# A change to a kernel

A Trainium2 kernel in raw Bass. Each change is traced through the code before it is run; then its result is given, and at the end why.

## The kernel

This version passes the check below. Parts that the changes do not touch are left out, as marked.

~~~python
from contextlib import ExitStack
import concourse.bass as bass
from concourse import mybir
ALU = mybir.AluOpType
ACT = mybir.ActivationFunctionType
AX = mybir.AxisListType
F32 = mybir.dt.float32
BF16 = mybir.dt.bfloat16
U8 = mybir.dt.uint8
MASKED = -1.0e30
LN_EPS = 1e-5
WINDOW = 64
QK_SCALE = 8.0
def has(k, count):
    return not isinstance(k, int) or 0 <= k < count
def need(eng, sem, value):
    if not isinstance(value, int) or value > 0:
        eng.wait_ge(sem, value)
def sweep(eng, body, first, last, steady, pairs):
    for k in range(first, steady):
        body(k, k % 2, k // 2)
    with eng.Fori(0, pairs) as p:
        for i in (steady, steady + 1):
            body(p * 2 + i, i % 2, p + i // 2)
    for k in range(steady + 2 * pairs, last + 1):
        body(k, k % 2, k // 2)
class Core:
    def __init__(self, nc, ctx, B, T, D, M):
        self.nc, self.sems = nc, []
        self.B, self.T, self.D, self.M = B, T, D, M
        self.x = self.sb(ctx, "x_all", [T, B, D])
        self.y = self.sb(ctx, "y_all", [T, B, D])
        self.hT = self.sb(ctx, "hT_all", [D, B, T])
        self.kT1 = self.sb(ctx, "kT1_all", [D, B, M])
        self.v1 = self.sb(ctx, "v1_all", [M, B, D])
        self.eye = self.sb(ctx, "eye", [128, 128])
        self.half = self.sb(ctx, "half", [128, 32])
        self.st = self.sb(ctx, "st_all", [T, B, 6])
        self.mv = self.sb(ctx, "mv_all", [T, B, 2])
        self.rs = self.sb(ctx, "rs_all", [T, B])
        self.bank = [ctx.enter_context(nc.psum_tensor(f"bank{i}", [128, 512], F32)) for i in range(8)]
    def sb(self, ctx, name, shape, dt=F32):
        return ctx.enter_context(self.nc.sbuf_tensor(name, shape, dt))
    def sem(self, name):
        self.sems.append(self.nc.alloc_semaphore(name=name))
        return self.sems[-1]
    def end_stage(self, ctx):
        self.nc.clear_and_free_semaphores(self.sems)
        self.sems = []
        self.nc.all_engine_barrier()
        ctx.close()
def on_rows(vector, rows):
    return bass.AP(vector.tensor, vector.offset, [[0, rows], *vector.ap])
def cross_attention_0(core, dram):
    nc, B, T, D, M = core.nc, core.B, core.T, core.D, core.M
    DK = 64
    H = dram["WqT0"].shape[1] // DK
    C = H // 2
    G = 4
    NG = H // G
    E = DK + 1
    SCALE = float(DK) ** 0.5
    x, y, hT, eye = core.x, core.y, core.hT, core.eye
    pj, ps, pt, pv = core.bank[0:2], core.bank[2:4], core.bank[4:6], core.bank[6:8]
    ctx = ExitStack()
    def sb(name, shape, dt=F32):
        return core.sb(ctx, "a_" + name, shape, dt)
    def sem(name):
        return core.sem("a_" + name)
    wq = sb("wq", [D, C, 128])
    wk = sb("wk", [D, C, 128])
    wv = sb("wv", [D, H * DK])
    wo = sb("wo", [128, C, D])
    bo = sb("bo", [T, D])
    wk1 = sb("wk1", [D, D])
    wv1 = sb("wv1", [D, D])
    bk1 = sb("bk1", [D, 1])
# ... lines 78 to 86 stand in the diff
    o = sb("o", [T, 2, H, DK])
    oT = sb("oT", [128, C, T])
    top = sb("top", [T, NG, G])
    rec = sb("rec", [T, 2, G])
    st = sb("st", [T, B, 6])
    mv = sb("mv", [T, B, 2])
    rs = sb("rs", [T, B])
    st1 = sb("st1", [T, 6])
    mv1 = sb("mv1", [T, 2])
    ve1 = sb("ve1", [T, 1])
    rs1 = sb("rs1", [T, 1])
    seen = sb("seen", [T, 2])
    x_loaded = sem("x_loaded")
    w_loaded = sem("w_loaded")
    unit_loaded = [sem("unit_loaded0"), sem("unit_loaded1")]
    filled = sem("filled")
    stats = sem("stats")
    varied = sem("varied")
    rooted = sem("rooted")
    normed = sem("normed")
    h_turned = sem("h_turned")
    hT_out = sem("hT_out")
# ... lines 109 to 115 stand in the diff
    s_gated = sem("s_gated")
    s_masked = sem("s_masked")
    s_topped = sem("s_topped")
    s_shifted = sem("s_shifted")
# ... lines 120 to 130 stand in the diff
        return k + 1, g + 2 - NG, 1 - par, hk + par
    with nc.Block() as block:
        @block.sync
        def _(sp):
            sp.dma_start(x[:, :, :], dram["x"].rearrange("b t d -> t b d")).then_inc(x_loaded, 16)
            sp.dma_start(eye[:, :], dram["eye"]).then_inc(x_loaded, 16)
            sp.dma_start(wk[:, :, :], dram["WkT0"].rearrange("d (c n) -> d c n", c=C)).then_inc(w_loaded, 16)
# ... lines 138 to 147 stand in the diff
            sp.dma_start(wv1[:, :], dram["Wv1"]).then_inc(w_loaded, 16)
            sp.dma_start(bk1[:, :], dram["bk1"].rearrange("(d a) -> d a", a=1)).then_inc(w_loaded, 16)
            sp.dma_start(bv1[:, :], on_rows(dram["bv1"], M)).then_inc(w_loaded, 16)
            sp.dma_start(wo[:, :, :], dram["WoT0"].rearrange("(c n) d -> n c d", c=C)).then_inc(w_loaded, 16)
            sp.dma_start(bo[:, :], on_rows(dram["bo0"], T)).then_inc(w_loaded, 16)
            load(1, 1, 0)
            sweep(sp, load, 2, B - 1, 2, (B - 2) // 2)
# ... lines 155 to 163 stand in the diff
            pool.wait_ge(w_loaded, 16 * NW)
# ... lines 165 to 173 stand in the diff
            for i in range(B // 4):
# ... lines 175 to 198 stand in the diff
                                                 ACT.Copy).then_inc(v_out, 1)
                    if has(k, B):
# ... lines 201 to 210 stand in the diff
            dve.wait_ge(x_loaded, 32)
            for b in range(B):
                nc.vector.bn_stats(st[:, b, :], x[:, b, :]).then_inc(stats, 1)
            for b in range(B):
                dve.wait_ge(stats, b + 1)
                nc.vector.bn_aggr(mv[:, b, :], st[:, b, :]).then_inc(stats, 1)
            dve.wait_ge(stats, 2 * B)
            nc.vector.tensor_scalar(mv[:, :, 1], mv[:, :, 1], LN_EPS, None, ALU.add).then_inc(varied, 1)
            dve.wait_ge(rooted, 1)
            for b in range(B):
                nc.vector.tensor_scalar(y[:, b, :], x[:, b, :], mv[:, b, 0:1], rs[:, b:b + 1],
                                        ALU.subtract, ALU.mult).then_inc(normed, 1)
            dve.wait_ge(w_loaded, 16 * NW)
            dve.wait_ge(bo_added, 1)
# ... lines 225 to 246 stand in the diff
                        if g_ == 0:
                            need(dve, o_turned, b_ * 2 - 2)
# ... lines 249 to 284 stand in the diff
            for b in range(B):
                if b % 4 == 0:
                    need(pe, hT_out, b // 4 - 1)
                pe.wait_ge(normed, b + 1)
                t = nc.tensor.transpose(pj[b // 4 % 2][:, b % 4 * T:b % 4 * T + T], y[:, b, :], eye[:, :])
                if b % 4 == 3:
# ... lines 291 to 364 stand in the diff
    nc, B, T, D = core.nc, core.B, core.T, core.D
    hT, pj = core.hT, core.bank[0:2]
    turned, out = core.sem(name + "_turned"), core.sem(name + "_out")
    lo, hi = slice(0, D // 2), slice(D // 2, D)
    def on_tensor(pe):
        for b in range(B):
            if b % 4 == 0:
                need(pe, out, b // 4 - 1)
            if made is not None:
                pe.wait_ge(made, b + 1)
            t = nc.tensor.transpose(pj[b // 4 % 2][:, b % 4 * T:b % 4 * T + T], src[:, b, :], core.eye[:, :])
            if b % 4 == 3:
                t.then_inc(turned, 1)
    def on_scalar(act):
        for i in range(B // 4):
            act.wait_ge(turned, i + 1)
            bank = pj[i % 2][:, :].rearrange("d (b t) -> d b t", t=T)
            if shifted:
                nc.scalar.activation(hT[lo, 4 * i:4 * i + 4, :], bank[lo, :, :], ACT.Copy)
                nc.scalar.activation(hT[hi, 4 * i:4 * i + 4, 1:T], bank[hi, :, 0:T - 1], ACT.Copy).then_inc(out, 1)
            else:
                nc.scalar.activation(hT[:, 4 * i:4 * i + 4, :], bank, ACT.Copy).then_inc(out, 1)
    return on_tensor, on_scalar, out
def local_attention(core, dram, layer):
    nc, B, T, D = core.nc, core.B, core.T, core.D
    DH = 64
    F = dram["wqkv"].shape[2] // 3
    H = F // DH
    C = H // 2
    G, NG = 4, H // 4
    E = DH + 1
    y, hT, eye = core.y, core.hT, core.eye
    b_oT, b_v, b_o, b_q, b_k, b_p = (core.bank[i] for i in (0, 1, 2, 3, 4, 7))
    b_s = core.bank[5:7]
    ctx = ExitStack()
    def sb(name, shape, dt=F32):
        return core.sb(ctx, f"b{layer}_{name}", shape, dt)
    def sem(name):
        return core.sem(f"b{layer}_{name}")
    w = sb("w", [D, 3 * F])
    wo = sb("wo", [128, C, D])
    cos = sb("cos", [T, 2, DH])
    sin = sb("sin", [T, 2, DH])
    gain = sb("gain", [T, 2, DH])
    ta = sb("ta", [T, 2, DH])
    tb = sb("tb", [T, 2, DH])
    far = sb("far", [T, T])
    farb = sb("farb", [T, G, T], BF16)
    eyeb = sb("eyeb", [T, T], BF16)
    hs = sb("hs", [D, 2, T])
    raw = sb("raw", [T, 2, 2, H, DH])
    sq = sb("sq", [T, 2, H, DH])
    ss = sb("ss", [T, 2, 2, H])
    ri = sb("ri", [T, 2, 2, H])
    rot = sb("rot", [T, 2, 2, H, DH])
    tmp = sb("tmp", [T, 2, H, DH])
    v = sb("v", [T, 2, H, E])
    qT = sb("qT", [128, C, T])
    kz = sb("kz", [128, C, 2, T])
    p = sb("p", [T, NG, G, T])
    pT = sb("pT", [T, NG, G, T])
    top = sb("top", [T, NG, G])
    rec = sb("rec", [T, NG, G])
    o = sb("o", [T, 2, H, DH])
    oT = sb("oT", [128, C, T])
    loaded = sem("loaded")
    filled = sem("filled")
# ... lines 432 to 435 left out
    q_full, k_full, v_full = sem("q_full"), sem("k_full"), sem("v_full")
    qk_out, v_out = sem("qk_out"), sem("v_out")
# ... lines 438 to 441 left out
    s_full, s_topped, s_shifted, p_made = sem("s_full"), sem("s_topped"), sem("s_shifted"), sem("p_made")
    p_turned, pT_out = sem("p_turned"), sem("pT_out")
    o_full, o_summed, o_out = sem("o_full"), sem("o_summed"), sem("o_out")
    o_turned, oT_out = sem("o_turned"), sem("oT_out")
    out_full, y_made = sem("out_full"), sem("y_made")
    NL = 6
    STEPS = dict(first=-1, last=B + 1, steady=3, pairs=(B - 6) // 2)
    with nc.Block() as block:
        @block.sync
        def _(sp):
            sp.dma_start(w[:, :], dram["wqkv"][layer, :, :]).then_inc(loaded, 16)
            sp.dma_start(cos[:, :, :], dram["cos"]).then_inc(loaded, 16)
            sp.dma_start(sin[:, :, :], dram["sin"]).then_inc(loaded, 16)
            sp.dma_start(gain[:, :, :], on_rows(dram["qk_gain"][layer, :, :], T)).then_inc(loaded, 16)
            sp.dma_start(far[:, :], dram["far"]).then_inc(loaded, 16)
            sp.dma_start(wo[:, :, :], dram["wo"][layer, :, :].rearrange("(c n) d -> n c d", c=C)).then_inc(loaded, 16)
        @block.gpsimd
        def _(pool):
            nc.gpsimd.memset(hT[D // 2:D, :, 0:1], 0.0).then_inc(filled, 1)
            pool.wait_ge(filled, 1)
            nc.gpsimd.memset(v[:, :, :, DH:E], 1.0).then_inc(filled, 1)
            nc.gpsimd.memset(kz[:, :, :, :], 0.0).then_inc(filled, 1)
            pool.wait_ge(tables, 3)
            def body(k, par, hk):
# ... lines 466 to 468 left out
                for i in range(2):
                    pool.wait_ge(qk_out, n * 2 + (i + 1))
                    need(pool, both_made, k * 2 + (i + 1))
                    for r in range(2):
                        at, of = slice(32 * r, 32 * r + 32), slice(32 - 32 * r, 64 - 32 * r)
                        m = nc.gpsimd.tensor_tensor(tmp[:, i, :, at], raw[:, other, i, :, of],
                                                    tb[:, i, at].unsqueeze(1).to_broadcast([T, H, 32]), ALU.mult)
                    m.then_inc(sin_made, 1)
                    if i == 0:
                        pool.wait_ge(bounded, n + 1)
                        nc.gpsimd.tensor_tensor(ri[:, other, :, :], ss[:, other, :, :],
                                                core.half[:, 0:2 * H].rearrange("t (i h) -> t i h", i=2),
                                                ALU.pow).then_inc(rooted, 1)
                    pool.wait_ge(cos_made, n * 2 + (i + 1))
                    pool.wait_ge(sin_made, n * 2 + (i + 1))
                    nc.gpsimd.tensor_tensor(rot[:, other, i, :, :], rot[:, other, i, :, :], tmp[:, i, :, :],
                                            ALU.add).then_inc(both_made, 1)
                    pool.wait_ge(both_made, n * 2 + (i + 1))
                    pool.wait_ge(rooted, n + 1)
                    nc.gpsimd.tensor_tensor(rot[:, other, i, :, :], rot[:, other, i, :, :],
                                            ri[:, other, i, :].unsqueeze(2).to_broadcast([T, H, DH]),
                                            ALU.mult).then_inc(rot_made, 1)
            sweep(pool, body, **STEPS)
        @block.scalar
        def _(act):
            act.wait_ge(filled, 3)
            turn_act(act)
            def body(k, par, hk):
                n, other = k + 1, 1 - par
                if has(n, B):
                    for i, (bank, full) in enumerate(((b_q, q_full), (b_k, k_full))):
# ... lines 500 to 502 left out
                        nc.scalar.activation(raw[:, other, i, :, :].rearrange("t h d -> t (h d)"), bank[:, :],
                                             ACT.Copy).then_inc(qk_out, 1)
# ... lines 505 to 507 left out
                for g in range(NG):
                    if has(k - 1, B):
                        act.wait_ge(p_turned, (k - 1) * NG + (g + 1))
                        need(act, o_full, (k - 2) * NG + (g + 1) if not isinstance(k, int) or k >= 2 else 0)
                        nc.scalar.activation(pT[:, g, :, :].rearrange("t h q -> t (h q)"), b_p[:, :],
                                             ACT.Copy).then_inc(pT_out, 1)
                    if g == 0 and has(k, B):
                        act.wait_ge(k_turned, k + 1)
                        for r in range(2):
                            rows = slice(64 * r, 64 * r + 64)
                            nc.scalar.activation(kz[rows, :, r, :], b_k[rows, :].rearrange("a (c t) -> a c t", t=T),
                                                 ACT.Copy).then_inc(kz_out, 1)
                for g in range(NG):
                    if has(k, B):
                        act.wait_ge(s_shifted, k * NG + (g + 1))
                        nc.scalar.activation(p[:, g, :, :], p[:, g, :, :], ACT.Exp).then_inc(p_made, 1)
                if has(n, B):
                    act.wait_ge(v_full, n + 1)
                    need(act, o_full, k * NG)
                    nc.scalar.activation(v[:, other, :, 0:DH], b_v[:, :].rearrange("t (h d) -> t h d", d=DH),
                                         ACT.Copy).then_inc(v_out, 1)
            sweep(act, body, **STEPS)
        @block.vector
        def _(dve):
            dve.wait_ge(loaded, 16 * NL)
            nc.vector.tensor_tensor(ta[:, :, :], cos[:, :, :], gain[:, :, :], ALU.mult).then_inc(tables, 1)
            for r in range(2):
                at, of = slice(32 * r, 32 * r + 32), slice(32 - 32 * r, 64 - 32 * r)
                nc.vector.tensor_tensor(tb[:, :, at], sin[:, :, at], gain[:, :, of], ALU.mult).then_inc(tables, 1)
            for i in range(G):
                nc.vector.tensor_copy(farb[:, i, :], far[:, :]).then_inc(farb_made, 1)
            nc.vector.tensor_copy(eyeb[:, :], eye[:, :]).then_inc(farb_made, 1)
            dve.wait_ge(tables, 3)
            dve.wait_ge(hT_out, B // 4)
            def stage(n, place):
                need(dve, v_full, n - 1)
                nc.vector.tensor_scalar(hs[:, place, :], hT[:, n, :], 1.0, None, ALU.mult).then_inc(h_staged, 1)
            stage(0, 0)
            def body(k, par, hk):
                n, other = k + 1, 1 - par
                if has(k, B):
                    dve.wait_ge(q_turned, k + 1)
                    nc.vector.tensor_copy(qT[:, :, :].rearrange("a c t -> a (c t)"), b_q[:, :]).then_inc(qT_out, 1)
                if has(k - 2, B):
                    dve.wait_ge(o_turned, k - 1)
                    nc.vector.tensor_copy(oT[:, :, :].rearrange("a c t -> a (c t)"), b_oT[:, :]).then_inc(oT_out, 1)
                if has(n, B):
                    for i in range(2):
                        dve.wait_ge(qk_out, n * 2 + (i + 1))
                        need(dve, q_turned if i == 0 else k_turned, n - 2 if not isinstance(k, int) or k > 1 else 0)
                        nc.vector.tensor_tensor(rot[:, other, i, :, :], raw[:, other, i, :, :],
                                                ta[:, i, :].unsqueeze(1).to_broadcast([T, H, DH]),
                                                ALU.mult).then_inc(cos_made, 1)
                    dve.wait_ge(squared, n + 1)
                    need(dve, rooted, n - 1)
                    nc.vector.tensor_reduce(ss[:, other, :, :], sq[:, :, :, :], AX.X, ALU.add).then_inc(summed, 1)
                    dve.wait_ge(summed, n + 1)
                    nc.vector.tensor_scalar(ss[:, other, :, :], ss[:, other, :, :], 1e-24, None, ALU.max).then_inc(bounded, 1)
                for g in range(NG):
                    if has(k, B):
                        dve.wait_ge(s_full, k * NG + (g + 1))
                        s = b_s[g][:, :].rearrange("t (h m) -> t h m", m=T)
                        nc.vector.tensor_reduce(top[:, g, :], s, AX.X, ALU.max).then_inc(s_topped, 1)
                        dve.wait_ge(s_topped, k * NG + (g + 1))
                        need(dve, p_turned, (k - 1) * NG + (g + 1))
                        nc.vector.tensor_tensor(p[:, g, :, :], s, top[:, g, :].unsqueeze(2).to_broadcast([T, G, T]),
                                                ALU.subtract).then_inc(s_shifted, 1)
                    if has(k - 1, B):
                        dve.wait_ge(o_full, (k - 1) * NG + (g + 1))
                        if g == 0:
                            need(dve, o_turned, k - 2)
                        src = b_o[:, 0:G * E].rearrange("t (h e) -> t h e", e=E)
                        nc.vector.reciprocal(rec[:, g, :], src[:, :, DH]).then_inc(o_summed, 1)
                        dve.wait_ge(o_summed, (k - 1) * NG + (g + 1))
                        nc.vector.tensor_tensor(o[:, other, g * G:g * G + G, :], src[:, :, 0:DH],
                                                rec[:, g, :].unsqueeze(2).to_broadcast([T, G, DH]),
                                                ALU.mult).then_inc(o_out, 1)
                    if g == 0 and has(k - 2, B):
                        dve.wait_ge(out_full, k - 1)
                        nc.vector.tensor_tensor(y[:, k - 2, :], y[:, k - 2, :], b_oT[:, 0:D], ALU.add).then_inc(y_made, 1)
                if has(k + 2, B) and isinstance(k, int) or not isinstance(k, int):
                    stage(k + 2, par)
            sweep(dve, body, **STEPS)
        @block.tensor
        def _(pe):
# ... lines 593 to 595 left out
            pe.wait_ge(farb_made, G + 1)
            def body(k, par, hk):
# ... lines 598 to 613 left out
                def turn_p(g):
                    pe.wait_ge(p_made, (k - 1) * NG + (g + 1))
# ... lines 616 to 618 left out
                    m.then_inc(p_turned, 1)
                def scores(g):
# ... lines 621 to 630 left out
                    m.then_inc(s_full, 1)
                def apply_p(g):
                    pe.wait_ge(pT_out, (k - 1) * NG + (g + 1))
                    pe.wait_ge(v_out, k)
# ... lines 635 to 648 left out
                if has(k - 2, B):
                    pe.wait_ge(o_out, (k - 1) * NG)
# ... lines 651 to 654 left out
                    m.then_inc(o_turned, 1)
# ... lines 656 to 660 left out
                if has(k - 2, B):
                    pe.wait_ge(oT_out, k - 1)
                    for c in range(C):
                        m = nc.tensor.matmul(b_oT[:, 0:D], oT[:, c, :], wo[:, c, :], start=(c == 0), stop=(c == C - 1))
                    m.then_inc(out_full, 1)
# ... lines 666 to 671 left out
def local_ffn(core, dram, layer):
    nc, T, D = core.nc, core.T, core.D
    J = 2
    U = core.B // J
    N = J * T
# ... lines 677 to 680 left out
    y, eye = core.y, core.eye
    b_sh, b_hT, b_g, b_a, b_out = core.bank[0], core.bank[1], core.bank[2:4], core.bank[4:6], core.bank[6]
    ctx = ExitStack()
    def sb(name, shape, dt=F32):
        return core.sb(ctx, f"c{layer}_{name}", shape, dt)
    def sem(name):
        return core.sem(f"c{layer}_{name}")
# ... lines 688 to 694 left out
    hT = sb("hT", [D, 2, N])
# ... lines 696 to 700 left out
    seen = sb("seen", [T, 2])
# ... lines 702 to 706 left out
    out_full, out_added, y_made = sem("out_full"), sem("out_added"), sem("y_made")
    NL = 5 + 3 * CH
    STEPS = dict(first=-1, last=U, steady=2, pairs=(U - 4) // 2)
    def chunk(bank, c):
        return bank[c // 2][0:sizes[c], c % 2 * N:c % 2 * N + N]
    with nc.Block() as block:
        @block.sync
        def _(sp):
            count = [0]
            def load(out, src):
                sp.dma_start(out, src).then_inc(loaded, 16)
# ... lines 718 to 730 left out
        def _(pool):
            def body(k, par, hk):
                n = k + 1
                if has(n, U):
                    pool.wait_ge(varied, n + 1)
                    nc.gpsimd.tensor_tensor(rs[:, :], mv[:, :, 1], core.half[:, 0:J], ALU.pow).then_inc(rooted, 1)
            sweep(pool, body, **STEPS)
        @block.scalar
        def _(act):
            act.wait_ge(loaded, 16 * NL)
            def body(k, par, hk):
# ... lines 742 to 749 left out
                if has(n, U):
                    act.wait_ge(turned, n + 1)
                    nc.scalar.activation(hT[:, other, :], b_hT[:, 0:N], ACT.Identity, bias=lb[:, :],
                                         scale=lg[:, 0:1]).then_inc(hT_out, 1)
            sweep(act, body, **STEPS)
        @block.vector
        def _(dve):
            dve.wait_ge(loaded, 16 * NL)
            def body(k, par, hk):
                n, other = k + 1, 1 - par
                if has(n, U):
                    need(dve, turned, k if not isinstance(k, int) or k > 0 else 0)
                    nc.vector.tensor_scalar(s[:, other, :, 0:D // 2], y[:, bass.ds(n * J, J), 0:D // 2], 1.0, None,
                                            ALU.mult).then_inc(low_made, 1)
# ... lines 764 to 778 left out
                    nc.vector.tensor_scalar(mv[:, :, 1], mv[:, :, 1], LN_EPS, None, ALU.add).then_inc(varied, 1)
# ... lines 780 to 784 left out
                if has(k, U):
                    for c in range(CH):
# ... lines 787 to 791 left out
                        nc.vector.scalar_tensor_tensor(hh[0:sizes[c], c, :], chunk(b_a, c), b1a[0:sizes[c], c:c + 1],
                                                       gl[0:sizes[c], c, :], ALU.add, ALU.mult).then_inc(h_made, 1)
                if has(k - 1, U):
                    dve.wait_ge(out_full, k)
                    at = y[:, bass.ds((k - 1) * J, J), :]
                    nc.vector.tensor_tensor(at, at, b_out[:, 0:J * D].rearrange("t (j d) -> t j d", j=J),
                                            ALU.add).then_inc(out_added, 1)
# ... lines 799 to 802 left out
        def _(pe):
# ... lines 804 to 834 left out
def norm_stream(core, name, y_into_x=False):
    nc, B, D = core.nc, core.B, core.D
# ... lines 837 to 861 left out
def cross_attention_1(core, dram):
    nc, B, T, D, M = core.nc, core.B, core.T, core.D, core.M
    J = 2
    U = B // J
    SCALE = float(D) ** -0.5
    x, y, hT, eye = core.x, core.y, core.hT, core.eye
    b_q, b_s, b_pT, b_o, b_oT, b_out = core.bank[2:8]
    ctx = ExitStack()
    def sb(name, shape, dt=F32):
        return core.sb(ctx, "d_" + name, shape, dt)
    def sem(name):
        return core.sem("d_" + name)
    wq, wo = sb("wq", [D, D]), sb("wo", [D, D])
    bq, bo = sb("bq", [D, 1]), sb("bo", [T, D])
    qT = sb("qT", [D, 2, J, T])
    top = sb("top", [T, J])
# ... lines 878 to 883 left out
    oT = sb("oT", [D, J, T])
# ... lines 885 to 888 left out
    q_full, q_out = sem("q_full"), sem("q_out")
    s_full, s_topped, s_low, p_made = sem("s_full"), sem("s_topped"), sem("s_low"), sem("p_made")
    p_turned, pT_out = sem("p_turned"), sem("pT_out")
    o_full, o_summed, o_out = sem("o_full"), sem("o_summed"), sem("o_out")
    o_turned, oT_out = sem("o_turned"), sem("oT_out")
    out_full, x_made = sem("out_full"), sem("x_made")
    NL = 4
    STEPS = dict(first=-1, last=U + 1, steady=3, pairs=(U - 4) // 2)
    with nc.Block() as block:
        @block.sync
        def _(sp):
# ... lines 900 to 904 left out
        def _(pool):
# ... lines 906 to 911 left out
        def _(act):
# ... lines 913 to 934 left out
        def _(dve):
# ... lines 936 to 963 left out
        def _(pe):
# ... lines 965 to 1003 left out
def quantised_ffn(core, dram, out):
    nc, B, T, D = core.nc, core.B, core.T, core.D
    I = dram["w_gate"].shape[0]
# ... lines 1007 to 1009 left out
    N = B * T // NT
# ... lines 1011 to 1013 left out
    x, y, hT, eye = core.x, core.y, core.hT, core.eye
# ... lines 1015 to 1017 left out
    def sb(name, shape, dt=F32):
        return core.sb(ctx, "e_" + name, shape, dt)
    def sem(name):
        return core.sem("e_" + name)
# ... lines 1022 to 1045 left out
    loaded, filled, w_steps, w_turned, w_out = sem("loaded"), sem("filled"), sem("w_steps"), sem("w_turned"), sem("w_out")
# ... lines 1047 to 1053 left out
    out_full, out_scaled, out_made = sem("out_full"), sem("out_scaled"), sem("out_made")
# ... lines 1055 to 1058 left out
    def piece(i):
        t, c = divmod(i, CH)
        return c, slice(0, sizes[c]), slice(t * N, t * N + N)
    NP = CH * NT
    with nc.Block() as block:
        @block.sync
        def _(sp):
# ... lines 1066 to 1079 left out
        def _(pool):
# ... lines 1081 to 1097 left out
            for i in range(NP):
                c, rows, cols = piece(i)
# ... lines 1100 to 1102 left out
        def _(act):
# ... lines 1104 to 1110 left out
            for i in range(NP):
                c, rows, cols = piece(i)
# ... lines 1113 to 1116 left out
            for i in range(NP):
                c, rows, cols = piece(i)
# ... lines 1119 to 1121 left out
        def _(dve):
# ... lines 1123 to 1167 left out
            for i in range(NP):
                c, rows, cols = piece(i)
# ... lines 1170 to 1183 left out
            for i in range(NP):
                c, rows, cols = piece(i)
# ... lines 1186 to 1196 left out
        def _(pe):
# ... lines 1198 to 1212 left out
            for i in range(NP):
                c, rows, cols = piece(i)
# ... lines 1215 to 1229 left out
def program(nc, dram, out):
    B, T, D = dram["x"].shape
    M = dram["ctxT"].shape[2]
    with ExitStack() as ctx:
        core = Core(nc, ctx, B, T, D, M)
# ... lines 1235 to 1240 left out
def layout(inputs):
# ... lines 1242 to 1244 left out
    B, T, D = arr("x").shape
    M = arr("ctx_1024").shape[1]
    H = arr("fside_Bx16xSxS2_0").shape[1]
    DH = arr("L0_ffn_q_scale").shape[1]
# ... lines 1249 to 1295 left out
def kernel(**inputs):
# ... lines 1297 to 1301 left out
    dram = {k[3:]: nc.dram_tensor(k, a.shape, mybir.dt.from_np(a.dtype), kind="ExternalInput").ap()
# ... lines 1303 to 1307 left out
~~~

## The check

Each version is built for the chip and then run in the instruction-level simulator with its race detector on. The run must end, and the outputs must be finite and agree with the reference within bounds. A version can fail by a data race, a semaphore race, a deadlock, NaN or inf, wrong values, a read of memory that it has not written, or a refusal by the build. The simulator fills memory that was never written with NaN and refuses most reads of bytes that still belong to an earlier tile.

## Change 1, to the kernel above

~~~diff
--- before.py
+++ after.py
@@ -78,9 +78,9 @@
     bv1 = sb("bv1", [M, D])
     ctxT = sb("ctxT", [D, 2, M])
     gate = sb("gate", [T, 2, H, M])
-    mask = sb("mask", [T, 2, H * M], U8)
+    mask = sb("mask", [T, 2, H, M], U8)
     qT = sb("qT", [128, 2, C, T])
-    kz = sb("kz", [128, 2, C, 2, M])
+    kT = sb("kT", [128, 2, C, M])
     v = sb("v", [M, 2, H, E])
     p = sb("p", [T, NG, G, M])
     pT = sb("pT", [M, 2, G, T])
@@ -109,7 +109,6 @@
     bo_added = sem("bo_added")
     q_full, q_out = sem("q_full"), sem("q_out")
     k_full, k_out = sem("k_full"), sem("k_out")
-    k_half = sem("k_half")
     v_full, v_out = sem("v_full"), sem("v_out")
     kv1_full, kv1_out = sem("kv1_full"), sem("kv1_out")
     s_full = sem("s_full")
@@ -120,11 +119,15 @@
     p_made = sem("p_made")
     p_turned, pT_out = sem("p_turned"), sem("pT_out")
     o_full, o_summed, o_out = sem("o_full"), sem("o_summed"), sem("o_out")
-    o_turned, oT_out = sem("o_turned"), sem("oT_out")
+    o_turned, oT_out = sem("o_turned"), [sem("oT_lo_out"), sem("oT_hi_out")]
     out_full, x_made = sem("out_full"), sem("x_made")
     x_stats, x_mean, x_var, x_root, y_made = sem("x_stats"), sem("x_mean"), sem("x_var"), sem("x_root"), sem("y_made")
     NW = 9
-    STEPS = dict(first=-1, last=B, steady=2, pairs=(B - 4) // 2)
+    STEPS = dict(first=-1, last=B + 1, steady=2, pairs=(B - 4) // 2)
+    KT1 = slice(G * E, G * E + M)
+    ROW = slice(512 - D, 512)
+    def heads(g):
+        return slice(2 * G * (g // 2) + g % 2, 2 * G * (g // 2 + 1), 2)
     def ahead(k, par, hk, g):
         if g + 2 < NG:
             return k, g + 2, par, hk
@@ -138,10 +141,9 @@
             sp.dma_start(wq[:, :, :], dram["WqT0"].rearrange("d (c n) -> d c n", c=C)).then_inc(w_loaded, 16)
             def load(k, par, hk):
                 need(sp, s_masked, (k - 1) * NG)
-                need(sp, kv1_full, k - 1)
                 sp.dma_start(ctxT[:, par, :], dram["ctxT"][k, :, :]).then_inc(unit_loaded[par], 16)
                 sp.dma_start(gate[:, par, :, :], dram["gate"][k, :, :, :]).then_inc(unit_loaded[par], 16)
-                sp.dma_start(mask[:, par, :], dram["mask"][k, :, :]).then_inc(unit_loaded[par], 16)
+                sp.dma_start(mask[:, par, :, :].rearrange("t h m -> t (h m)"), dram["mask"][k, :, :]).then_inc(unit_loaded[par], 16)
             load(0, 0, 0)
             sp.dma_start(wv[:, :], dram["WvT0"]).then_inc(w_loaded, 16)
             sp.dma_start(wk1[:, :], dram["Wk1"]).then_inc(w_loaded, 16)
@@ -155,9 +157,8 @@
         @block.gpsimd
         def _(pool):
             nc.gpsimd.memset(core.half[:, :], -0.5).then_inc(filled, 1)
-            nc.gpsimd.memset(kz[:, :, :, :, :], 0.0).then_inc(filled, 1)
             nc.gpsimd.memset(v[:, :, :, :], 1.0).then_inc(filled, 1)
-            pool.wait_ge(filled, 3)
+            pool.wait_ge(filled, 2)
             pool.wait_ge(varied, 1)
             nc.gpsimd.tensor_tensor(rs[:, :], mv[:, :, 1], core.half[:, 0:B], ALU.pow).then_inc(rooted, 1)
             pool.wait_ge(normed, B)
@@ -165,9 +166,16 @@
             nc.gpsimd.tensor_tensor(x[:, :, :], x[:, :, :], bo[:, :].unsqueeze(1).to_broadcast([T, B, D]),
                                     ALU.add).then_inc(bo_added, 1)
             def body(k, par, hk):
-                if has(k - 1, B):
-                    pool.wait_ge(x_var, k)
-                    nc.gpsimd.tensor_tensor(rs1[:, :], ve1[:, :], core.half[:, 0:1], ALU.pow).then_inc(x_root, 1)
+                for g in range(NG):
+                    b, gg, _, _ = ahead(k, par, hk, g)
+                    if has(b, B):
+                        pool.wait_ge(s_topped, b * NG + (gg + 1))
+                        nc.gpsimd.tensor_tensor(p[:, gg, :, :], p[:, gg, :, :],
+                                                top[:, gg, :].unsqueeze(2).to_broadcast([T, G, M]),
+                                                ALU.subtract).then_inc(s_shifted, 1)
+                    if g == 1 and has(k - 2, B):
+                        pool.wait_ge(x_var, k - 1)
+                        nc.gpsimd.tensor_tensor(rs1[:, :], ve1[:, :], core.half[:, 0:1], ALU.pow).then_inc(x_root, 1)
             sweep(pool, body, **STEPS)
         @block.scalar
         def _(act):
@@ -175,24 +183,29 @@
                 act.wait_ge(h_turned, i + 1)
                 nc.scalar.activation(hT[:, 4 * i:4 * i + 4, :].rearrange("d b t -> d (b t)"), pj[i % 2][:, :],
                                      ACT.Copy).then_inc(hT_out, 1)
-            act.wait_ge(filled, 3)
+            act.wait_ge(filled, 2)
             def body(k, par, hk):
                 n, other = k + 1, 1 - par
                 for g in range(NG):
-                    if g == 1 and has(n, B):
-                        for i in range(2):
+                    b, gg = (k, g + 1) if g + 1 < NG else (n, 0)
+                    if has(b, B):
+                        act.wait_ge(s_shifted, b * NG + (gg + 1))
+                        nc.scalar.activation(p[:, gg, :, :], p[:, gg, :, :], ACT.Exp, scale=SCALE).then_inc(p_made, 1)
+                    for i in range(2):
+                        four = slice(4 * i, 4 * i + 4)
+                        if g == 0 and has(n, B):
                             act.wait_ge(q_full, n * 2 + (i + 1))
-                            nc.scalar.activation(qT[:, other, 4 * i:4 * i + 4, :].rearrange("a c t -> a (c t)"),
-                                                 pj[i][:, :], ACT.Copy).then_inc(q_out, 1)
-                        for i in range(2):
+                            nc.scalar.activation(qT[:, other, four, :].rearrange("a c t -> a (c t)"), pj[i][:, :],
+                                                 ACT.Copy).then_inc(q_out, 1)
+                        if g == 1 and has(n, B):
                             act.wait_ge(k_full, n * 2 + (i + 1))
-                            for r in range(2):
-                                rows = slice(64 * r, 64 * r + 64)
-                                nc.scalar.activation(kz[rows, other, 4 * i:4 * i + 4, r, :],
-                                                     pj[i][rows, 0:4 * M].rearrange("a (c m) -> a c m", m=M),
-                                                     ACT.Copy).then_inc(k_out, 1)
-                    if g == 3 and has(n, B):
-                        for i in range(2):
+                            nc.scalar.activation(kT[:, other, four, :].rearrange("a c m -> a (c m)"),
+                                                 pj[i][:, 0:4 * M], ACT.Copy).then_inc(k_out, 1)
+                        if g == 2 and i == 0 and has(k - 1, B):
+                            act.wait_ge(o_turned, (k - 1) * 2 + 1)
+                            nc.scalar.activation(oT[:, four, :].rearrange("a c t -> a (c t)"), pj[i][:, :],
+                                                 ACT.Copy).then_inc(oT_out[0], 1)
+                        if g == 3 and has(n, B):
                             act.wait_ge(v_full, n * 2 + (i + 1))
                             nc.scalar.activation(v[:, other, 8 * i:8 * i + 8, 0:DK],
                                                  pj[i][0:M, :].rearrange("m (h d) -> m h d", d=DK),
@@ -201,10 +214,6 @@
                         act.wait_ge(p_turned, k * NG + (g + 1))
                         nc.scalar.activation(pT[:, g % 2, :, :].rearrange("m g t -> m (g t)"), pt[g % 2][0:M, :],
                                              ACT.Copy).then_inc(pT_out, 1)
-                    b, gg, _, _ = ahead(k, par, hk, g)
-                    if has(b, B):
-                        act.wait_ge(s_shifted, b * NG + (gg + 1))
-                        nc.scalar.activation(p[:, gg, :, :], p[:, gg, :, :], ACT.Exp, scale=SCALE).then_inc(p_made, 1)
             sweep(act, body, **STEPS)
         @block.vector
         def _(dve):
@@ -225,22 +234,6 @@
             def body(k, par, hk):
                 n, other = k + 1, 1 - par
                 for g in range(NG):
-                    b, gg, bp, hb = ahead(k, par, hk, g)
-                    if has(b, B):
-                        dve.wait_ge(unit_loaded[bp], hb * 48 + 48)
-                        need(dve, p_turned, b * NG + (gg + 1 - NG))
-                        dve.wait_ge(s_full, b * NG + (gg + 1))
-                        nc.vector.tensor_tensor(p[:, gg, :, :], ps[gg % 2][:, 0:G * M].rearrange("t (h m) -> t h m", m=M),
-                                                gate[:, bp, gg * G:gg * G + G, :], ALU.mult).then_inc(s_gated, 1)
-                        dve.wait_ge(s_gated, b * NG + (gg + 1))
-                        flat = p[:, gg, :, :].rearrange("t h m -> t (h m)")
-                        nc.vector.scalar_tensor_tensor(flat, mask[:, bp, gg * G * M:(gg + 1) * G * M], MASKED, flat,
-                                                       ALU.mult, ALU.add).then_inc(s_masked, 1)
-                    if g == 3 and has(k - 1, B):
-                        for i in range(2):
-                            dve.wait_ge(o_turned, (k - 1) * 2 + (i + 1))
-                            nc.vector.tensor_copy(oT[:, 4 * i:4 * i + 4, :].rearrange("a c t -> a (c t)"),
-                                                  pj[i][:, :]).then_inc(oT_out, 1)
                     b_, g_, op = (k, g - 2, par) if g >= 2 else (k - 1, g + 2, other)
                     if has(b_, B):
                         dve.wait_ge(o_full, b_ * NG + (g_ + 1))
@@ -249,36 +242,49 @@
                         src = pv[g_ % 2][:, 0:G * E].rearrange("t (h e) -> t h e", e=E)
                         nc.vector.reciprocal(rec[:, g_ % 2, :], src[:, :, DK]).then_inc(o_summed, 1)
                         dve.wait_ge(o_summed, b_ * NG + (g_ + 1))
-                        nc.vector.tensor_tensor(o[:, op, g_ * G:g_ * G + G, :], src[:, :, 0:DK],
+                        nc.vector.tensor_tensor(o[:, op, heads(g_), :], src[:, :, 0:DK],
                                                 rec[:, g_ % 2, :].unsqueeze(2).to_broadcast([T, G, DK]),
                                                 ALU.mult).then_inc(o_out, 1)
+                    if g == 3 and has(n, B):
+                        dve.wait_ge(kv1_full, n + 1)
+                        nc.vector.tensor_scalar(core.kT1[:, n, :], pv[1][:, KT1], bk1[:, 0:1], None, ALU.add)
+                        nc.vector.tensor_tensor(core.v1[:, n, :], pv[1][0:M, ROW], bv1[:, :],
+                                                ALU.add).then_inc(kv1_out, 1)
+                    if g == 0 and has(k - 2, B):
+                        dve.wait_ge(out_full, k - 1)
+                        nc.vector.tensor_tensor(x[:, k - 2, :], x[:, k - 2, :], pv[0][:, ROW], ALU.add).then_inc(x_made, 1)
+                    if g == 1 and has(k - 2, B):
+                        dve.wait_ge(x_stats, k - 1)
+                        nc.vector.tensor_copy(seen[:, 1:2], st1[:, 0:1])
+                        nc.vector.bn_aggr(mv1[:, :], st1[:, :]).then_inc(x_mean, 1)
+                    b, gg, bp, hb = ahead(k, par, hk, g)
+                    if has(b, B):
+                        dve.wait_ge(unit_loaded[bp], hb * 48 + 48)
+                        need(dve, p_turned, b * NG + (gg + 1 - NG))
+                        dve.wait_ge(s_full, b * NG + (gg + 1))
+                        nc.vector.tensor_tensor(p[:, gg, :, :], ps[gg % 2][:, 0:G * M].rearrange("t (h m) -> t h m", m=M),
+                                                gate[:, bp, heads(gg), :], ALU.mult).then_inc(s_gated, 1)
+                    if g == 0 and has(k - 2, B):
+                        dve.wait_ge(x_made, k - 1)
+                        nc.vector.tensor_copy(seen[:, 0:1], eye[:, 0:1])
+                        nc.vector.bn_stats(st1[:, :], x[:, k - 2, :]).then_inc(x_stats, 1)
+                    if g == 1 and has(k - 2, B):
+                        dve.wait_ge(x_mean, k - 1)
+                        nc.vector.tensor_scalar(ve1[:, :], mv1[:, 1:2], LN_EPS, None, ALU.add).then_inc(x_var, 1)
+                    if has(b, B):
+                        dve.wait_ge(s_gated, b * NG + (gg + 1))
+                        nc.vector.scalar_tensor_tensor(p[:, gg, :, :], mask[:, bp, heads(gg), :], MASKED, p[:, gg, :, :],
+                                                       ALU.mult, ALU.add).then_inc(s_masked, 1)
+                    if g == 2 and has(k - 2, B):
+                        dve.wait_ge(x_root, k - 1)
+                        nc.vector.tensor_scalar(y[:, k - 2, :], x[:, k - 2, :], mv1[:, 0:1], rs1[:, 0:1],
+                                                ALU.subtract, ALU.mult).then_inc(y_made, 1)
+                    if g == 2 and has(k - 1, B):
+                        dve.wait_ge(o_turned, k * 2)
+                        nc.vector.tensor_copy(oT[:, 4:8, :].rearrange("a c t -> a (c t)"), pj[1][:, :]).then_inc(oT_out[1], 1)
                     if has(b, B):
                         dve.wait_ge(s_masked, b * NG + (gg + 1))
                         nc.vector.tensor_reduce(top[:, gg, :], p[:, gg, :, :], AX.X, ALU.max).then_inc(s_topped, 1)
-                        dve.wait_ge(s_topped, b * NG + (gg + 1))
-                        nc.vector.tensor_tensor(p[:, gg, :, :], p[:, gg, :, :],
-                                                top[:, gg, :].unsqueeze(2).to_broadcast([T, G, M]),
-                                                ALU.subtract).then_inc(s_shifted, 1)
-                    if g == 3 and has(n, B):
-                        dve.wait_ge(kv1_full, n + 1)
-                        nc.vector.tensor_scalar(core.kT1[:, n, :], pj[0][:, 0:M], bk1[:, 0:1], None, ALU.add)
-                        nc.vector.tensor_tensor(core.v1[:, n, :], pj[0][0:M, 128:128 + D], bv1[:, :],
-                                                ALU.add).then_inc(kv1_out, 1)
-                    if g == 3 and has(k - 1, B):
-                        b = k - 1
-                        dve.wait_ge(out_full, b + 1)
-                        nc.vector.tensor_tensor(x[:, b, :], x[:, b, :], pj[1][:, 0:D], ALU.add).then_inc(x_made, 1)
-                        dve.wait_ge(x_made, b + 1)
-                        nc.vector.tensor_copy(seen[:, 0:1], eye[:, 0:1])
-                        nc.vector.bn_stats(st1[:, :], x[:, b, :]).then_inc(x_stats, 1)
-                        dve.wait_ge(x_stats, b + 1)
-                        nc.vector.tensor_copy(seen[:, 1:2], st1[:, 0:1])
-                        nc.vector.bn_aggr(mv1[:, :], st1[:, :]).then_inc(x_mean, 1)
-                        dve.wait_ge(x_mean, b + 1)
-                        nc.vector.tensor_scalar(ve1[:, :], mv1[:, 1:2], LN_EPS, None, ALU.add).then_inc(x_var, 1)
-                        dve.wait_ge(x_root, b + 1)
-                        nc.vector.tensor_scalar(y[:, b, :], x[:, b, :], mv1[:, 0:1], rs1[:, 0:1],
-                                                ALU.subtract, ALU.mult).then_inc(y_made, 1)
             sweep(dve, body, **STEPS)
         @block.tensor
         def _(pe):
@@ -291,74 +297,89 @@
                     t.then_inc(h_turned, 1)
             pe.wait_ge(hT_out, B // 4)
             pe.wait_ge(w_loaded, 16 * NW)
+            def piece(k, par, hk, g, i):
+                n, other = k + 1, 1 - par
+                if g == 0 and has(n, B):
+                    need(pe, v_out, k * 2 + (i + 1))
+                    for c in range(4):
+                        m = nc.tensor.matmul(pj[i][:, c * T:c * T + T], wq[:, 4 * i + c, :], hT[:, n, :])
+                    m.then_inc(q_full, 1)
+                if g == 1 and has(n, B):
+                    if i == 0:
+                        pe.wait_ge(unit_loaded[other], (hk + par) * 48 + 48)
+                    pe.wait_ge(q_out, n * 2 + (i + 1))
+                    for c in range(4):
+                        m = nc.tensor.matmul(pj[i][:, c * M:c * M + M], wk[:, 4 * i + c, :], ctxT[:, other, :])
+                    m.then_inc(k_full, 1)
+                if g == 2 and has(k - 1, B):
+                    if has(n, B):
+                        pe.wait_ge(k_out, n * 2 + (i + 1))
+                    else:
+                        pe.wait_ge(v_out, B * 2)
+                        need(pe, oT_out[i], k - 1)
+                    if i == 0:
+                        pe.wait_ge(o_out, k * NG)
+                    for c in range(4 * i, 4 * i + 4):
+                        m = nc.tensor.transpose(pj[i][:, c % 4 * T:c % 4 * T + T],
+                                                o[:, other, 2 * c:2 * c + 2, :].rearrange("t h d -> t (h d)"), eye[:, :])
+                    m.then_inc(o_turned, 1)
+                if g == 3 and has(n, B):
+                    if has(k - 1, B):
+                        pe.wait_ge(oT_out[i], k)
+                    else:
+                        pe.wait_ge(k_out, n * 2 + (i + 1))
+                    m = nc.tensor.matmul(pj[i][0:M, :], ctxT[:, other, :], wv[:, i * 512:i * 512 + 512])
+                    m.then_inc(v_full, 1)
             def body(k, par, hk):
                 n, other = k + 1, 1 - par
                 for g in range(NG):
-                    if g == 1 and has(n, B):
-                        pe.wait_ge(unit_loaded[other], (hk + par) * 48 + 48)
-                        for i in range(2):
-                            need(pe, *((kv1_out, n) if i == 0 else (x_made, n - 2)))
-                            for c in range(4):
-                                m = nc.tensor.matmul(pj[i][:, c * T:c * T + T], wq[:, 4 * i + c, :], hT[:, n, :])
-                            m.then_inc(q_full, 1)
-                        for i in range(2):
-                            pe.wait_ge(q_out, n * 2 + (i + 1))
-                            for c in range(4):
-                                m = nc.tensor.matmul(pj[i][:, c * M:c * M + M], wk[:, 4 * i + c, :], ctxT[:, other, :])
-                            m.then_inc(k_full, 1)
+                    piece(k, par, hk, g, 0)
                     b, gg, bp, _ = ahead(k, par, hk, g)
                     if has(b, B):
                         need(pe, s_gated, b * NG + (gg - 1))
                         if g == 2:
-                            pe.wait_ge(k_out, b * 4 + 4)
+                            pe.wait_ge(q_out, b * 2 + 2)
+                            pe.wait_ge(k_out, b * 2 + 2)
                         for i in range(G):
-                            h = gg * G + i
-                            m = nc.tensor.matmul(ps[gg % 2][:, i * M:i * M + M], qT[:, bp, h // 2, :],
-                                                 kz[:, bp, h // 2, h % 2, :])
+                            h = heads(gg).start + 2 * i
+                            rows = slice(h % 2 * DK, h % 2 * DK + DK)
+                            m = nc.tensor.matmul(ps[gg % 2][:, i * M:i * M + M], qT[rows, bp, h // 2, :],
+                                                 kT[rows, bp, h // 2, :])
                         m.then_inc(s_full, 1)
-                    if g == 3 and has(n, B):
-                        for i in range(2):
-                            if has(k - 1, B):
-                                pe.wait_ge(oT_out, (k - 1) * 2 + (i + 1))
-                            m = nc.tensor.matmul(pj[i][0:M, :], ctxT[:, other, :], wv[:, i * 512:i * 512 + 512])
-                            m.then_inc(v_full, 1)
+                    piece(k, par, hk, g, 1)
                     if has(k, B):
                         pe.wait_ge(p_made, k * NG + (g + 1))
                         need(pe, pT_out, k * NG + (g - 1))
                         for i in range(G):
                             m = nc.tensor.transpose(pt[g % 2][0:M, i * T:i * T + T], p[:, g, i, :], eye[:, :])
                         m.then_inc(p_turned, 1)
-                    if g == 3 and has(n, B):
-                        pe.wait_ge(v_out, n * 2 + 2)
-                        nc.tensor.matmul(pj[0][:, 0:M], wk1[:, :], ctxT[:, other, :])
-                        m = nc.tensor.matmul(pj[0][0:M, 128:128 + D], ctxT[:, other, :], wv1[:, :])
+                    b_, g_, bp_ = (k, g - 1, par) if g else (k - 1, NG - 1, other)
+                    last_out = b_ * NG + (g_ - 1)
+                    need(pe, o_out, min(last_out, B * NG) if isinstance(k, int) else last_out)
+                    if g == 2 and has(n, B):
+                        need(pe, kv1_out, n)
+                        nc.tensor.matmul(pv[1][:, KT1], wk1[:, :], ctxT[:, other, :])
+                        m = nc.tensor.matmul(pv[1][0:M, ROW], ctxT[:, other, :], wv1[:, :])
                         m.then_inc(kv1_full, 1)
-                    b_, g_, bp_ = (k, g - 1, par) if g else (k - 1, NG - 1, other)
+                    if g == 3 and has(k - 1, B):
+                        pe.wait_ge(oT_out[0], k)
+                        pe.wait_ge(oT_out[1], k)
+                        need(pe, x_made, k - 1)
+                        for c in range(C):
+                            m = nc.tensor.matmul(pv[0][:, ROW], oT[:, c, :], wo[:, c, :], start=(c == 0), stop=(c == C - 1))
+                        m.then_inc(out_full, 1)
                     if has(b_, B):
                         pe.wait_ge(pT_out, b_ * NG + (g_ + 1))
-                        pe.wait_ge(v_out, b_ * 2 + 2)
-                        need(pe, o_out, b_ * NG + (g_ - 1))
+                        if g == 1:
+                            pe.wait_ge(v_out, b_ * 2 + 2)
+                        if g == 0 and has(k, B):
+                            pe.wait_ge(kv1_out, k + 1)
+                        if g_ % 2 == 0:
+                            need(pe, x_made, k - 1 if g_ == 0 else k - 2)
                         for i in range(G):
                             m = nc.tensor.matmul(pv[g_ % 2][:, i * E:i * E + E], pT[:, g_ % 2, i, :],
-                                                 v[:, bp_, g_ * G + i, :])
+                                                 v[:, bp_, heads(g_).start + 2 * i, :])
                         m.then_inc(o_full, 1)
-                    if g == 2 and has(k - 1, B):
-                        if has(n, B):
-                            pe.wait_ge(k_out, n * 4 + 4)
-                        else:
-                            pe.wait_ge(kv1_out, B)
-                            pe.wait_ge(x_made, k - 1)
-                        pe.wait_ge(o_out, k * NG)
-                        for c in range(C):
-                            m = nc.tensor.transpose(pj[c // 4][:, c % 4 * T:c % 4 * T + T],
-                                                    o[:, other, 2 * c:2 * c + 2, :].rearrange("t h d -> t (h d)"), eye[:, :])
-                            if c % 4 == 3:
-                                m.then_inc(o_turned, 1)
-                    if g == 3 and has(k - 1, B):
-                        pe.wait_ge(oT_out, k * 2)
-                        for c in range(C):
-                            m = nc.tensor.matmul(pj[1][:, 0:D], oT[:, c, :], wo[:, c, :], start=(c == 0), stop=(c == C - 1))
-                        m.then_inc(out_full, 1)
             sweep(pe, body, **STEPS)
     core.end_stage(ctx)
 def turn_stream(core, name, src, shifted, made=None):
~~~

### Trace

**1. Hunks in order.**
- Buffers: mask becomes [T,2,H,M]. kz, with its zeroed halves, becomes kT [128,2,C,M].
- Semaphores: `k_half` goes and `oT_out` becomes two semaphores. `last` becomes B+1. New names are KT1 (columns 260 to 260+M), ROW (512-D to 512) and heads(g).
- sync: the load drops its kv1_full wait.
- gpsimd: the kz memset goes and filled falls to 2. Pool takes over the p minus top subtraction, and rs1 moves to k-2.
- scalar: exp moves to the head of each g. kT is copied whole, and oT's low half is copied here.
- vector: heads are strided, kv1 reads pv[1], the out addition reads pv[0], and the layer norm is spread over g=0..2 for block k-2.
- tensor: piece() splits the pj work. Scores contract 64 rows, and kv1 and out share the pv banks with apply.

**2. Shapes.** hT is filled from all 128 partitions of pj and `four` transposes of T fill 512 columns, so D=T=128. The head count comes from a 16-wide input and two v pieces of 512, so H=16, C=8, NG=4. ROW is 384:512. KT1 ends at 260+M, and apply ends at 260. KT1 would meet ROW only for M above 124. M is not printed. `fside_Bx16xSxS2` names a second extent apart from S, and `pt[g % 2][0:M, :]` treats M as less than the full partition count. That suggests a smaller M but does not prove it.

**3. Does the head order stay consistent?** heads(0)=0,2,4,6; heads(1)=1,3,5,7; heads(2)=8,10,12,14; heads(3)=9,11,13,15. Scores use `h = heads(gg).start + 2 * i`. The gate, the mask, v and the write to o all use the same heads(). The o transpose then takes heads 2c and 2c+1 in natural order, matching wo. Values agree.

**4. Row tiles.** `rows = slice(h % 2 * DK, ...)` is 0:64 for even gg and 64:128 for odd gg, with the operands of each matmul starting at the same partition. The Trainium skill, on PSUM, warns that different row tiles must not write one bank at once. h%2 equals gg%2, so ps[0] only ever sees rows 0:64 and ps[1] only 64:128. In pv, an M-row apply and a 128-row out both include row 0, so they are not separate row tiles. Closed.

**5. pj order.** In body k, q waits v_out 2k+i+1, meaning block k's v has been read. k waits q_out. The o transposes wait k_out, and v waits `oT_out[i], k`.
- k=-1: q needs 0 or less, so no wait. v takes the else branch, k_out 1 and 2.
- k=0: q needs v_out 1 and 2, and v again takes the else branch.
- k=B-1 and k=B: the transposes wait v_out 2B and oT_out k-1.

Each write follows the previous read of its bank. ACT reads pj[0] and DVE reads pj[1] for oT, and v waits for its own half.

**6. Can kv1 in pv[1] meet DVE?** At g=2 of body k, last_out is 4k+0, so every o read of block k-1 is done, including (k-1,3) on pv[1]. `need(pe, kv1_out, n)` covers the previous kv1 read. Apply (k,1) follows on PE. DVE at g=3 first waits o_full 4k+2 for that apply, then reads kv1. The next write to pv[1] is apply (k,3) at g=0 of body k+1, which waits kv1_out k+2, exactly the count after that read. At k=0, g=0 there is no apply, and the g=2 write needs kv1_out 1. At k=B no kv1 is left unread. Closed.

**7. Can out in pv[0] meet DVE?** At g=3 of body k, last_out is 4k+1, so (k,0) has been read. x_made k-1 says the out of block k-2 has been read. Eight accumulating matmuls run together, then apply (k,2), whose start clears only bits once accumulation is complete. DVE at g=0 of body k+1 reads o (k,2) first and then ROW. Apply (k+1,0) at g=1 waits x_made k, the count after that addition. At k=B, min gives 4B and the out of B-1 still runs; DVE adds it in body B+1. Closed.

**8. Does dropping kv1_full free ctxT too soon?** load(k) waits s_masked 4(k-1), so (k-2,3) is masked. That score was issued in PE body k-2 at g=1. The ctxT reads of block k-2 are all in body k-3, at g=1, 2 and 3. The TensorEngine page of the Trainium skill says matmuls complete in program order, so s_full of the later score covers them. For load(2), s_masked 4 follows body 0's g=1, after body -1. Gate and mask reads are covered directly. Closed.

**9. p through four engines.** DVE gates, masks and reduces; s_topped releases Pool; s_shifted releases ACT; p_made releases the PE transpose. Rewriting p[:, gg] waits p_turned of block b-1, which also proves Pool has read top[:, gg]. The Pool operands are SBUF and lie in the same partitions, so no cross-core read arises.

ACT takes exp (k,g+1) at g, while Pool produces (k,g+2). (0,0) comes from k=-1 g=2 and is used at k=-1 g=3; (0,1) is used at k=0 g=0. For blocks past B both are guarded.

**10. Other buffers.**
- qT and kT: q_full and k_full of block n follow the scores of k-1 on PE.
- v: v_full in g=3 follows apply (k-1,3) at g=0. The apply waits v_out at g=1 only, which precedes its later groups. The ones column is written before filled 2, and both remaining memsets count.
- pT: p_turned (k,g) is issued after apply (k,g-2).
- o: `o_turned, b_ * 2 - 2` covers the slot's previous block.
- oT: o_turned of k-1 is issued after the out matmuls of k-2.
- kT needs no zero fill; both 64-row halves come from pj.

**11. Cycles, over a middle trip.** DVE g=2 waits o_turned 2k from PE piece 1, which needs k_out from ACT g=1 and o_out 4k from DVE g=1. Scores (k+1,0), between the pieces, need s_gated 4k+3 from DVE g=0. ACT g=1 exp (k,2) needs s_topped from DVE g=0. At g=3, PE's v needs oT from ACT and DVE g=2. ACT g=3 exp (n,0) needs s_topped from DVE g=2, and p_turned (k,3) needs exp (k,3) from ACT g=2. Pool at g=1 waits x_var k-1, which DVE issues before s_topped (k,3). All edges point back in time.

**12. Norm chain.** x_made, x_stats and x_mean each stand between a DVE writer and its reader. The rs1 rewrite follows the next x_var, issued after y. In the last trip B+1, all of g=0..2 still runs for block B-1, and Pool's `last` matches.

**13. Weighing.** No fault was found. The riskiest new access is out and kv1 sharing the pv banks with apply. It is closed by `need(pe, x_made, k - 1 if g_ == 0 else k - 2)` and `pe.wait_ge(kv1_out, k + 1)`. The residue is the unseen M against KT1 and ROW. The forecast is a pass.

Verdict before the run: it passes the check (chance of passing: 83 in 100).

### Result

The version passed the check.

## Why change 1 passed

A near version failed with a data race:

~~~text
PsumBankConflict: PSUM bank conflict (core 0): PE WRITE(bank2) and the earlier PE WRITE(bank2) both use PSUM bank 2, partitions 0-31, and nothing orders them: the earlier instruction is PE instruction #33 and engine PE is only synchronized with PE instructions through #32. PSUM collision: two Tensor Engine matmuls from different row tiles (stationary operands at SBUF partitions 0 and 64, tiling mode 64x128) write the same PSUM bank quadrant (partitions 0-127 and 0-127) without ordering. The PE array runs different row tiles of one tiling mode concurrently; on trn2 this is NRT error 1004 (PSUM_COLLISION) at 4 or more fp32 columns per matmul and silently wrong sums at 1-2 columns.
[cut]
~~~

From that version to this one (the hunks that bear on the fault; 7 others are left out):

~~~diff
--- before.py
+++ after.py
@@ -127,4 +127,6 @@
     KT1 = slice(G * E, G * E + M)
     ROW = slice(512 - D, 512)
+    def heads(g):
+        return slice(2 * G * (g // 2) + g % 2, 2 * G * (g // 2 + 1), 2)
     def ahead(k, par, hk, g):
         if g + 2 < NG:
@@ -341,5 +342,5 @@
                             pe.wait_ge(k_out, b * 2 + 2)
                         for i in range(G):
-                            h = gg * G + i
+                            h = heads(gg).start + 2 * i
                             rows = slice(h % 2 * DK, h % 2 * DK + DK)
                             m = nc.tensor.matmul(ps[gg % 2][:, i * M:i * M + M], qT[rows, bp, h // 2, :],
~~~

The easiest place to break is the 64-row score matmul: `rows = slice(h % 2 * DK, h % 2 * DK + DK)` puts a head's operands at SBUF partition 0 or 64, two different row tiles. The PSUM page of the Trainium skill and the message give the same rule: different row tiles of one tiling mode may not write one bank quadrant without ordering, and PE program order is not that ordering.

The near version took `h = gg * G + i`, so the four heads of a group alternated parity inside `ps[gg % 2]`. Its message names bank2, stationary operands at partitions 0 and 64, and PE instruction #33 with PE synchronised only through #32. That is likely two adjacent score matmuls, since `ps` is `core.bank[2:4]`.

Here `h = heads(gg).start + 2 * i` steps by two from `2 * G * (g // 2) + g % 2`, so `h % 2` equals `gg % 2`: bank 2 sees only rows 0 to 63 and bank 3 only rows 64 to 127. The groups become 0,2,4,6; 1,3,5,7; 8,10,12,14; 9,11,13,15. The kernel before the change was protected by `kz`, whose zeroed halves let every score contract all 128 rows as one row tile.

The trace in hindsight. The forecast was right. Step 4 decided it: it quoted the row slice, cited the row-tile warning and closed it by h%2 equal to gg%2, the very difference from the near version. Step 3 closed the values by head order. Step 13 ranked the shared `pv` banks as riskier, though the row tiles are where the near version broke. The recounted waits in steps 5 to 8 hold: v_out 2k+i+1, o_out 4k and 4k+1, kv1_out k+2, x_made k, s_masked 4(k-1). Step 2 left M open, as M is not printed. The pass settles that the build and the check accept the shapes used, and that the trips run without deadlock in the simulator; a chip was not run.

To carry over. When a matmul's contraction is cut from 128 rows to 64-row halves, check for each PSUM bank quadrant that all unsynchronised matmuls of one tiling mode into it start at the same SBUF partition; PE program order does not order different row tiles of one tiling mode.
